# A change to a kernel

A Trainium2 kernel in raw Bass. Each change is traced through the code before it is run; then its result is given, and at the end why.

## The inputs

From the reference program:

~~~python
kernel_name = 'mk_seq_preln_d1_jaxref_r4_102af7'
~~~

The reference program's inputs, by name, type and shape:

~~~text
L0_attn_x: float32 [8, 512, 256]
L0_attn_qkv_w: float32 [768, 256]
L0_attn_out_w: float32 [256, 256]
L0_ffn_w1_w: float32 [1024, 256]
L0_ffn_w1_s: float32 [1024]
L0_ffn_w2_w: float32 [1024, 256]
L0_ffn_w2_s: float32 [1024]
L0_ffn_h1_w: float32 [1024, 1024]
L0_ffn_h1_s: float32 [1024]
L0_ffn_h2_w: float32 [1024, 1024]
L0_ffn_h2_s: float32 [1024]
L0_ffn_w3_w: float32 [256, 1024]
L0_ffn_w3_s: float32 [256]
~~~

## The kernel

This version passes the check below. Parts that the changes do not touch are left out, as marked.

~~~python
import concourse.bass as bass
from concourse import mybir
from contextlib import ExitStack
F32 = mybir.dt.float32
F32R = mybir.dt.float32r
U16 = mybir.dt.uint16
I32 = mybir.dt.int32
ALU = mybir.AluOpType
ACT = mybir.ActivationFunctionType
AX = mybir.AxisListType
P = 128
NB, SEQ, EMB = 8, 512, 256
HEADS, HD = 16, 16
HID = 1024
NT = SEQ // P
NF = EMB // P
NH = HID // P
HPT = P // HD
NGLOB = 4
SCALE = HD ** -0.5
LN_EPS = 1e-5
FAR_OFF = 3.0e38
UH = 4
UNITS = NT * HEADS // UH
GROUPS = HEADS // UH
LATER = UNITS - GROUPS
FAR = UNITS - 2 * GROUPS
KEYS = 2 * P
COLS = KEYS + NGLOB
SM_RING = 3
STAT_RING = 4
PARTS = 4
PAIRS = HEADS // 2
SPLIT_SCALE = (-SCALE, 1.0)
Q_PARTS, K_PARTS = (0, 0, 1, 1), (2, 3, 2, 3)
SAVES = PARTS
LOADS = 2 * NF
T_LAG, PV_LAG = 2, 3
HALVES = 2 * UNITS
GATED = 2 * NH
DEEP = 2 * NH
HALF = SEQ // 2
STEPS = UNITS + NT
SLOTS, SLOT = NH, HID
H1_AT, H2_AT, DN_AT, UP_AT = 0, NH, 2 * NH, 2 * NH + 2
CHUNKS = UP_AT + 4
DN_SLOTS, UP_SLOTS = (0, 1), (2, 3, 4, 5)
FIRST = {0: H1_AT, 1: H1_AT + 1, 2: UP_AT, 3: UP_AT + 1, 4: UP_AT + 2, 5: UP_AT + 3, 6: H1_AT + 6, 7: H1_AT + 7}
STAGED = [n for n in range(CHUNKS) if n not in FIRST.values()]
CHECKS = CHUNKS // 2
CHECK_AT = 4
DOWN_BANKS = (2, 3, 0, 1)
GELU_TILES = ((0, 4), (4, 6), (6, 7), (7, 8))
BEFORE = ("t0", "t1", "qk0", "qk1", "qk2", "qk3", "gs", "vg")
ROUND = ("t0", "t1", "qk0", "qk1", "qk2", "qk3", "o0", "gs", "o1", "pg0", "o2", "n0", "pg1", "n1", "n2", "o3",
         "vg", "n3")
LN1_STEPS, QK_STEP, GS_STEP = (1, 2), 3, 8
def wait(engine, semaphore, value):
    if value > 0:
        engine.wait_ge(semaphore, value)
def layer_kernel(nc, x, qkvT, outT, ffn_w, ffn_s, s3row, rope, mask, small, out):
    x_v = x.rearrange("b (t p) e -> b p t e", p=P)
    out_v = out.rearrange("b (t p) e -> b t p e", p=P)
    qk_scratch = [[nc.dram_tensor(f"qk_scratch{c % 2}{f}", (2, PAIRS // NF, P, SEQ), F32, kind="Internal").ap()
                   for f in range(NF)] for c in range(2)]
    w_scratch = nc.dram_tensor("w_scratch", (P, CHUNKS * SLOT), F32, kind="Internal").ap()
    W_UP, W_H1 = 0, 2 * NF * HID
    W_H2 = W_H1 + NH * HID
    W_DN = W_H2 + NH * HID
    def chunk_of_weights(n):
        if n < DN_AT:
            layer, m = divmod(n, NH)
            at = (W_H1, W_H2)[layer]
            return ffn_w[:, at:at + NH * HID].rearrange("p (k o) -> p k o", o=HID)[:, :, m * P:(m + 1) * P]
        if n < UP_AT:
            at = W_DN + (n - DN_AT) * SLOT
            return ffn_w[:, at:at + SLOT].rearrange("p (k o) -> p k o", o=P)
        m = 2 * (n - UP_AT)
        return ffn_w[:, W_UP:W_H1].rearrange("p (u o) -> p u o", o=HID)[:, :, m * P:(m + 2) * P]
    ctx = ExitStack()
    with ctx:
        def sem(name):
            return ctx.enter_context(nc.semaphore(name))
        base = (nc.sbuf_base + 31) // 32 * 32
        arena_bytes = (nc.sbuf_usable_end - base) // 32 * 32 - 64
        ctx.enter_context(nc.sbuf_tensor("arena", [P, arena_bytes // 4], F32))
        used = [base]
        def sb(name, shape, dt=F32, at=None):
            size = 4
            for n in shape[1:]:
                size *= n
            if at is None:
                at = used[0]
                used[0] = (at + size + 31) // 32 * 32
                assert used[0] <= base + arena_bytes, (name, used[0] - base, arena_bytes)
            return nc.alloc_sbuf_tensor_at(name, shape, dt, offset=at)
        W = sb("W", [P, SLOTS, SLOT], F32R)
# ... lines 98 to 112 left out
        Ks = sb("Ks", [P, PAIRS, SEQ], F32R)
        Qs = sb("Qs", [P, PAIRS, 2, P], F32R)
        Sm = sb("Sm", [P, SM_RING, UH, COLS])
        PT = sb("PT", [P, 2, 2, UH, P])
# ... lines 117 to 165 left out
        at = 0
# ... lines 167 to 172 left out
        assert at + UH * NGLOB + 4 * UH == small.shape[1]
        def unit_scores(n, lo=0, hi=KEYS):
            return Sm[:, n % SM_RING, :, lo:hi]
        bank = [ctx.enter_context(nc.psum_tensor(f"bank{i}", [P, 512], F32)) for i in range(8)]
        MISC = bank[6]
        consts_loaded = sem("consts_loaded")
        qkv_loaded = sem("qkv_loaded")
        attn_loaded = sem("attn_loaded")
        scratch_written = [sem(f"scratch_written{n}") for n in range(CHUNKS)]
        w_loaded = [sem(f"w_loaded{n}") for n in range(SLOTS)]
        stage_loaded = [sem(f"stage_loaded{n}") for n in range(len(STAGED) // 2)]
        x_loaded = sem("x_loaded")
        x1_loaded = sem("x1_loaded")
        y_copied = sem("y_copied")
        y_stored = sem("y_stored")
        split_saved = [[sem(f"split_saved{f}{kind}") for kind in "qk"] for f in range(NF)]
        stacked = [sem(f"stacked{t}") for t in range(NT)]
        low_added = sem("low_added")
        low_summed = sem("low_summed")
        low_found = sem("low_found")
        low_ready = sem("low_ready")
        bn1_done = sem("bn1_done")
        mv1_done = sem("mv1_done")
        ve1_done = sem("ve1_done")
        rstd1_done = sem("rstd1_done")
        xn1_done = sem("xn1_done")
        ln1_turned = sem("ln1_turned")
        xnT_done = sem("xnT_done")
        qk_done = sem("qk_done")
        cos_done = sem("cos_done")
        rot_done = sem("rot_done")
        sin_done = sem("sin_done")
# ... lines 205 to 215 left out
        v_zeroed = sem("v_zeroed")
# ... lines 217 to 221 left out
        s_done = sem("s_done")
# ... lines 223 to 257 left out
        y_done = sem("y_done")
        block = ctx.enter_context(nc.Block())
        N_CONST = 5
        def has_a(r):
            return r + 1 < NB
        def has_q(r):
            return r + 2 < NB
        def tile_at(n, lag):
            i, rest = divmod(n - lag, GROUPS)
            return i if rest == 0 and 0 <= i < NT else None
        @block.sync
        def _(sp):
            def save_split(b, f, kind):
                sp.wait_ge(split_done, 2 * NF * b + 2 * f + kind + 1)
                if b >= 2:
                    for t in range(NT):
                        sp.wait_ge(stacked[t], 16 * LOADS * (b - 1))
                rows = qk_scratch[b % 2][f][kind].rearrange("s (e a d) c -> a s e d c", e=2, a=PARTS)
                for part, source in enumerate((Q_PARTS, K_PARTS)[kind]):
                    sp.dma_start(rows[part].rearrange("s e d c -> (s e) d c"),
                                 split[:, source, :].bitcast(F32)).then_inc(split_saved[f][kind], 16)
            def load_stacks(b, t):
                if t == 0:
                    for f in range(NF):
                        for kind in range(2):
                            sp.wait_ge(split_saved[f][kind], 16 * SAVES * (b + 1))
                    wait(sp, s_done, HALVES * b)
                if t >= 2:
                    sp.wait_ge(s_done, HALVES * b + 2 * GROUPS * (t - 1))
                cols = slice(t * P, (t + 1) * P)
                for f in range(NF):
                    pairs = slice(f * PAIRS // NF, (f + 1) * PAIRS // NF)
                    for kind, dst in enumerate((Qs[:, pairs, t % 2, :], Ks[:, pairs, cols])):
                        sp.dma_start(dst.bitcast(F32),
                                     qk_scratch[b % 2][f][kind].rearrange("s p c -> p s c")[:, :, cols])\
                            .then_inc(stacked[t], 16)
            def save_weights(n):
                src = chunk_of_weights(n)
                sp.dma_start(w_scratch[:, n * SLOT:(n + 1) * SLOT].rearrange("p (k o) -> p k o", o=src.shape[2]), src)\
                    .then_inc(scratch_written[n], 16)
            def load_weights(n, slot):
                sp.wait_ge(scratch_written[n], 16)
                sp.dma_start(W[:, slot, :].bitcast(F32), w_scratch[:, n * SLOT:(n + 1) * SLOT])\
                    .then_inc(w_loaded[slot], 16)
            def stage_weights(n):
                for j in (2 * n, 2 * n + 1):
                    dst = stage_a[:, j, :] if j < 8 else stage_b[:, j - 8, :]
                    src = chunk_of_weights(STAGED[j])
                    sp.dma_start(dst.rearrange("p (k o) -> p k o", o=src.shape[2]), src)\
                        .then_inc(stage_loaded[n], 16)
            def load_x(b):
                wait(sp, rope_done, 2 * NF * b)
                sp.dma_start(x_in[:, :, :], x_v[b]).then_inc(x_loaded, 16)
            def load_x1(b):
                if b:
                    sp.wait_ge(y_copied, 16 * b)
                    sp.wait_ge(xn2_done, NT * b)
                sp.dma_start(x1[:, :, :], x_v[b]).then_inc(x1_loaded, 16)
            def store_y(b):
                for t in range(NT):
                    sp.wait_ge(y_done, NT * b + t + 1)
                    sp.dma_start(out_v[b, t], y_acc[:, t, :]).then_inc(y_stored, 16)
            def copy_x1(b):
                if b:
                    sp.wait_ge(y_stored, 16 * NT * b)
                else:
                    sp.wait_ge(low_summed, CHECKS)
                sp.wait_ge(x1_added, NT * (b + 1))
                sp.dma_start(y_acc[:, :, :], x1[:, :, :]).then_inc(y_copied, 16)
            def beside_attention(r):
                deep = max(r, 0) * DEEP
                for n in range(UNITS):
                    if r >= 0:
                        sp.wait_ge(deep_done, deep + n + 1)
                        if n < NH:
                            load_weights(H2_AT + n, n)
                        elif n - NH in DN_SLOTS:
                            load_weights(DN_AT + n - NH, n - NH)
                        elif r + 1 < NB:
                            if n - NH in UP_SLOTS:
                                load_weights(UP_AT + UP_SLOTS.index(n - NH), n - NH)
                            else:
                                load_weights(H1_AT + n - NH, n - NH)
                    if has_a(r):
                        if n == 3:
                            load_stacks(r + 1, 2)
                        if n == 7:
                            load_stacks(r + 1, 3)
                    if has_q(r):
                        if n in (4, 5, 6, 7):
                            save_split(r + 2, (n - 4) // 2, n % 2)
                        if n == 8 and r + 3 < NB:
                            load_x(r + 3)
                if has_q(r):
                    load_stacks(r + 2, 0)
                    load_stacks(r + 2, 1)
            sp.dma_start(x_in[:, :, :], x_v[0]).then_inc(x_loaded, 16)
            sp.dma_start(consts[:, :], small).then_inc(consts_loaded, 16)
            sp.dma_start(qkv_w[:, :, :], qkvT).then_inc(qkv_loaded, 16)
            sp.dma_start(cos_sin[:, :, :], rope).then_inc(attn_loaded, 16)
            sp.dma_start(msk[:, :, :], mask).then_inc(attn_loaded, 16)
            sp.dma_start(out_w[:, :, :], outT).then_inc(attn_loaded, 16)
            sp.dma_start(scales[:, :, :], ffn_s).then_inc(attn_loaded, 16)
            sp.dma_start(s3[:, :], s3row.broadcast_to([P, EMB])).then_inc(attn_loaded, 16)
            load_x1(0)
            for n in range(3):
                stage_weights(n)
            for f in range(NF):
                for kind in range(2):
                    save_split(0, f, kind)
            load_x(1)
            load_stacks(0, 0)
            load_stacks(0, 1)
            for slot in range(SLOTS):
                save_weights(FIRST[slot])
            for n in range(3, len(STAGED) // 2):
                stage_weights(n)
            for slot in range(SLOTS):
                load_weights(FIRST[slot], slot)
            beside_attention(-1)
            for n in STAGED:
                save_weights(n)
            for r in range(NB):
                if r:
                    sp.wait_ge(down_done, NT * r)
                    for slot in DN_SLOTS:
                        load_weights(H1_AT + slot, slot)
                    store_y(r - 1)
# ... lines 386 to 395 left out
        def _(pe):
            def misc_free(r, name):
# ... lines 398 to 411 left out
                done, count = {
                    "t": (xnT_done, NF * b + i + 1), "q": (rot_done, 2 * NF * b + i + 1), "g": (gs_kept, b + 1),
                    "v": (vg_kept, b + 1), "o": (x1_added, NT * a + i + 1), "p": (glob_kept, 2 * a + i + 1),
                    "n": (x2lo_done, NT * a + i + 1)}[name[0]]
                wait(pe, done, count)
            def ln1_transposes(r, half):
                b = r + 2
                misc_free(r, f"t{half}")
                for t in (2 * half, 2 * half + 1):
                    pe.wait_ge(xn1_done, NT * b + t + 1)
                    for f in range(NF):
                        mm = nc.tensor.transpose(MISC[:, f * 2 * P + t % 2 * P:f * 2 * P + (t % 2 + 1) * P],
                                                 x_in[:, t, f * P:(f + 1) * P], ident)
                mm.then_inc(ln1_turned, 1)
            def qk_projection(r, n):
                b, f, kind = r + 2, n // 2, n % 2
                misc_free(r, f"qk{n}")
                if n == 0:
                    pe.wait_ge(xnT_done, NF * (b + 1))
                col = kind * EMB + f * P
                for kk in range(NF):
                    mm = nc.tensor.matmul(MISC[:, :], qkv_w[:, kk, col:col + P], xnT[:, kk, :],
                                          start=(kk == 0), stop=(kk == NF - 1))
                mm.then_inc(qk_done, 1)
            def global_scores(r):
                b = r + 2
                misc_free(r, "gs")
                pe.wait_ge(kg_done, b + 1)
                for i in range(2):
                    for f in range(NF):
                        col = (i * NF + f) * HPT * NGLOB
                        mm = nc.tensor.matmul(MISC[:, col:col + HPT * NGLOB], q[:, f, (i + 2) * P:(i + 3) * P],
                                              Kg[:, f, :, :].rearrange("p h j -> p (h j)"), start=True, stop=True)
                mm.then_inc(g_done, 1)
            def v_projection(r):
                b = r + 2
                for t in range(NT):
                    if t < 2:
                        wait(pe, (prev_kept, cur_kept)[t], (LATER, UNITS)[t] * (b - 1))
                    else:
                        pe.wait_ge(v_kept, 2 * NT * b + 2 * (t - 1))
                    for kk in range(NF):
                        mm = nc.tensor.matmul(bank[4 + t % 2][:, 0:EMB], xnT[:, kk, t * P:(t + 1) * P],
                                              qkv_w[:, kk, 2 * EMB:3 * EMB], start=(kk == 0), stop=(kk == NF - 1))
                    mm.then_inc(v_done, 1)
                misc_free(r, "vg")
                pe.wait_ge(xg_done, b + 1)
                for kk in range(NF):
                    mm = nc.tensor.matmul(MISC[0:HEADS * NGLOB, 0:EMB],
                                          xnG[:, kk, :, :].rearrange("p h j -> p (h j)"),
                                          qkv_w[:, kk, 2 * EMB:3 * EMB], start=(kk == 0), stop=(kk == NF - 1))
                mm.then_inc(vg_done, 1)
            def scores(a, n):
                i, g = n // GROUPS, n % GROUPS
                if g == 0:
                    pe.wait_ge(stacked[i], 16 * LOADS * (a + 1))
                if n:
                    pe.wait_ge(s_free, HALVES * a + 2 * n)
                elif a:
                    pe.wait_ge(mul_done, GATED * a)
                lo = 0 if i else P
                for half in range(2):
                    for c2 in range(2):
                        rows = slice(half * PARTS * HD, (half + 1) * PARTS * HD)
                        pair = g * UH // 2 + c2
                        mm = nc.tensor.matmul(bank[2 + half][:, c2 * KEYS + lo:(c2 + 1) * KEYS],
                                              Qs[rows, pair, i % 2, :],
                                              Ks[rows, pair, i * P + lo - P:(i + 1) * P], start=True, stop=True)
                    mm.then_inc(s_done, 1)
            def turn_cur(a, n):
                pe.wait_ge(exp_done, UNITS * a + n + 1)
                if n:
                    pe.wait_ge(cur_kept, UNITS * a + n)
                else:
                    pe.wait_ge(v_kept, 2 * NT * (a + 1))
                for c in range(UH):
                    mm = nc.tensor.transpose(bank[5][:, c * P:(c + 1) * P], unit_scores(n, P)[:, c, :], ident)
                mm.then_inc(cur_turned, 1)
            def turn_prev(a, n):
                if n < GROUPS:
                    return
                wait(pe, prev_kept, LATER * a + n - GROUPS)
                for c in range(UH):
                    mm = nc.tensor.transpose(bank[4][:, c * P:(c + 1) * P], Sm[:, n % SM_RING, c, 0:P], ident)
                mm.then_inc(prev_turned, 1)
            def turn_globals(r, i):
                a = r + 1
                misc_free(r, f"pg{i}")
                pe.wait_ge(pg_done, FAR * a + GROUPS * (i + 1))
                nc.tensor.transpose(MISC[0:HEADS * NGLOB, 0:P], Pg[:, i, :, :, :, :].rearrange("p f c u j -> p (f c u j)"),
                                    ident).then_inc(glob_turned, 1)
            def weighted_values(a, n):
# ... lines 504 to 506 left out
                if i:
                    pe.wait_ge(prev_kept, LATER * a + n - GROUPS + 1)
                if g == 0:
                    wait(pe, pv_kept, NT * a + i)
                out = bank[7][:, f * P:(f + 1) * P]
                v = (v_even, v_odd)[g % 2]
# ... lines 513 to 532 left out
            def out_projection(r, i):
                a = r + 1
                misc_free(r, f"o{i}")
                pe.wait_ge(pv_kept, NT * a + i + 1)
                for f in range(NF):
                    mm = nc.tensor.matmul(MISC[:, 0:EMB], featT[:, f, i * P:(i + 1) * P], out_w[:, f, :],
                                          start=(f == 0), stop=(f == NF - 1))
                mm.then_inc(o_done, 1)
            def ln2_transposes(r, i):
                a = r + 1
                misc_free(r, f"n{i}")
                pe.wait_ge(xn2_done, NT * a + i + 1)
                for f in range(NF):
                    mm = nc.tensor.transpose(MISC[:, f * P:(f + 1) * P], xn2[:, i, f * P:(f + 1) * P], ident)
                mm.then_inc(ln2_turned, 1)
            def gated_tile(r, s, general):
                half, m = s // NH, s % NH
                if s < 4:
                    if r:
                        pe.wait_ge(y_done, NT * (r - 1) + s + 1)
                    elif s == 0:
                        pe.wait_ge(s_free, HALVES)
                else:
                    pe.wait_ge(mul_done, GATED * r + s - 3)
                if m == 0:
                    pe.wait_ge(x2lo_done, NT * r + NT // 2 * (half + 1))
                slot = UP_SLOTS[m // 2]
                if half == 0 and m % 2 == 0:
# ... lines 561 to 602 left out
            def down_tile(r, t, general):
                if t < 2:
                    if has_a(r):
                        pe.wait_ge(s_free, HALVES * (r + 2))
                    else:
                        pe.wait_ge(mul_done, GATED * (r + 1))
# ... lines 609 to 663 left out
            def beside_attention(r, general):
                for n in range(STEPS):
                    step(r, n, general)
                if has_q(r):
                    v_projection(r)
# ... lines 669 to 683 left out
            def rounds(general):
                for r in range(NB):
                    for s in range(GATED):
                        if s == 3:
                            ln2_transposes(r - 1, NT - 1)
                        gated_tile(r, s, general)
                    beside_attention(r, general)
# ... lines 691 to 695 left out
        def _(act):
            def keep_xnT(r, half):
                act.wait_ge(ln1_turned, NF * (r + 2) + half + 1)
                nc.scalar.copy(xnT[:, :, half * HALF:(half + 1) * HALF],
                               MISC[:, :].rearrange("p (f q) -> p f q", f=NF)).then_inc(xnT_done, 1)
            def split_hi(r, n):
                b, f, kind = r + 2, n // 2, n % 2
                act.wait_ge(rope_done, 2 * NF * b + n + 1)
                wait(act, split_saved[1 - f][kind], 16 * SAVES * (b + f))
                nc.scalar.activation(split[:, 2 * kind, :], (q, k)[kind][:, f, :], ACT.Copy,
                                     scale=SPLIT_SCALE[kind]).then_inc(qkhi_done, 1)
            def keep_v(r):
                b = r + 2
                if b:
                    act.wait_ge(pv_done, UNITS * b)
                else:
                    act.wait_ge(v_zeroed, 2)
                for t in range(NT):
                    act.wait_ge(v_done, NT * b + t + 1)
                    for unit, v in enumerate((v_even, v_odd)):
                        half = lambda tile: tile.rearrange("p (c u d) -> p c u d", u=2, d=HD)[:, :, unit, :]
                        nc.scalar.copy(half(v[:, t, :]), half(bank[4 + t % 2][:, 0:EMB])).then_inc(v_kept, 1)
            def exponentials(a, n):
                i, g, r = n // GROUPS, n % GROUPS, n % STAT_RING
                c0, c1 = (0 if i else P), (COLS if i > 1 else KEYS)
                act.wait_ge(s_free, HALVES * a + 2 * n + 2)
                if i > 1:
                    act.wait_ge(gs_placed, FAR * a + n - 2 * GROUPS + 1)
# ... lines 724 to 731 left out
            def keep_prev(a, n):
                act.wait_ge(prev_turned, LATER * a + n - GROUPS + 1)
                wait(act, pv_done, UNITS * a + n - 1)
                nc.scalar.copy(PT[:, n % 2, 0, :, :].rearrange("p c q -> p (c q)"), bank[4][:, :])\
                    .then_inc(prev_kept, 1)
            def keep_globals(a, i):
                act.wait_ge(glob_turned, 2 * a + i + 1)
                wait(act, pv_done, UNITS * a + (3 * GROUPS if i else 0))
                nc.scalar.copy(PgT[:, :], MISC[0:HEADS * NGLOB, 0:P]).then_inc(glob_kept, 1)
            def gelu(r, layer, part):
                m0, m1 = GELU_TILES[part]
                sums, full, hi = ((b_sum, b_act, b_hi), (a_sum, a_act, a_hi))[layer]
                act.wait_ge(sum_kept, DEEP * r + NH * layer + m1)
                nc.scalar.activation(full[:, m0:m1, :], sums[:, m0:m1, :], ACT.Gelu)
                nc.scalar.activation(hi[:, m0:m1, :], sums[:, m0:m1, :], ACT.Gelu).then_inc(gelu_done, 1)
            def keep_x2hi(a, i):
                act.wait_ge(ln2_turned, NT * a + i + 1)
                nc.scalar.copy(x2_hi[:, :, i * P:(i + 1) * P],
                               MISC[:, 0:EMB].rearrange("p (f q) -> p f q", f=NF)).then_inc(x2hi_done, 1)
# ... lines 751 to 764 left out
            CHECK_ORDER = [*range(SLOTS // 2, CHECKS), *range(SLOTS // 2)]
            def gated(r):
                def up_hi(s):
                    half, m = s // NH, s % NH
                    cols = slice(half * HALF, (half + 1) * HALF)
                    act.wait_ge(mul_done, GATED * r + s + 1)
                    nc.scalar.copy(a_hi[:, m, cols], a_act[:, m, cols]).then_inc(uphi_done, 1)
                for s in range(GATED):
                    act.wait_ge(gated_done, GATED * r + s + 1)
# ... lines 774 to 782 left out
            def beside_attention(r):
                a, with_a, with_q, with_f = r + 1, has_a(r), has_q(r), r >= 0
                for n in range(STEPS):
                    if with_q and n - 1 in LN1_STEPS:
                        keep_xnT(r, n - 1 - LN1_STEPS[0])
                    if with_q and 0 <= n - QK_STEP - 2 < 2 * NF:
                        split_hi(r, n - QK_STEP - 2)
                    if with_f and n in (NH, 2 * NH):
                        gelu(r, n // NH - 1, 3)
                    if with_a:
                        if n == 14:
                            keep_globals(a, 0)
                        if n < UNITS:
                            exponentials(a, n)
                        if GROUPS <= n - T_LAG < UNITS:
                            keep_prev(a, n - T_LAG)
                        if n == UNITS:
                            keep_x2hi(a, 0)
                        if n == UNITS + 1:
                            keep_globals(a, 1)
                        if n in (UNITS + 2, UNITS + 3):
                            keep_x2hi(a, n - UNITS - 1)
                    if with_f and n % NH == 4 and n < 2 * NH:
                        gelu(r, n // NH, 0)
                    if with_f and n % NH == 6 and n < 2 * NH:
                        gelu(r, n // NH, 1)
                    if with_f and n % NH == 7 and n < 2 * NH:
                        gelu(r, n // NH, 2)
                    if r == -1 and 0 <= n - CHECK_AT < CHECKS:
                        check_weights(CHECK_ORDER[n - CHECK_AT])
                if with_q:
                    keep_v(r)
# ... lines 815 to 825 left out
        def _(dve):
            def ln1_stats(b, t):
                if t == 0:
                    dve.wait_ge(x_loaded, 16 * (b + 1))
                nc.vector.bn_stats(bn1[:, t, :], x_in[:, t, :]).then_inc(bn1_done, 1)
                dve.wait_ge(bn1_done, NT * b + t + 1)
                nc.vector.bn_aggr(mv1[:, t, :], bn1[:, t, :]).then_inc(mv1_done, 1)
            def ln1_apply(b, t):
                dve.wait_ge(rstd1_done, NT * b + t + 1)
                nc.vector.tensor_scalar(x_in[:, t, :], x_in[:, t, :], mv1[:, t, 0:1], rstd1[:, t:t + 1],
                                        ALU.subtract, ALU.mult).then_inc(xn1_done, 1)
            def rotary(b, n):
                dst = (q, k)[n % 2][:, n // 2, :]
                dve.wait_ge(qk_done, 2 * NF * b + n + 1)
                if n >= 2:
                    dve.wait_ge(rope_done, 2 * NF * b + n - 1)
                nc.vector.tensor_tensor(dst, MISC[:, :], cos_sin[:, 0, :], ALU.mult).then_inc(cos_done, 1)
                nc.vector.stream_shuffle(rot[:, n % 2, :], MISC[:, :], [p ^ 1 for p in range(32)])\
                    .then_inc(rot_done, 1)
            def split_lo(b, n):
                f, kind = n // 2, n % 2
                dve.wait_ge(qkhi_done, 2 * NF * b + n + 1)
                nc.vector.scalar_tensor_tensor(split[:, 2 * kind + 1, :], (q, k)[kind][:, f, :], SPLIT_SCALE[kind],
                                               split[:, 2 * kind, :].bitcast(F32), ALU.mult, ALU.subtract)\
                    .then_inc(split_done, 1)
            def global_keys(b):
                dve.wait_ge(rope_done, 2 * NF * (b + 1))
                nc.vector.tensor_tensor(
                    Kg[:, :, :, :], k[:, :, 0:NGLOB].unsqueeze(2).broadcast_to([P, NF, HPT, NGLOB]),
                    headmask.unsqueeze(1).unsqueeze(3).broadcast_to([P, NF, HPT, NGLOB]), ALU.mult).then_inc(kg_done, 1)
            def keep_global_scores(b):
                dve.wait_ge(g_done, b + 1)
                wait(dve, gs_current, b)
                nc.vector.tensor_copy(Gs_next[:, :, :, :].rearrange("p i h j -> p (i h j)"),
                                      MISC[:, 0:2 * HEADS * NGLOB]).then_inc(gs_kept, 1)
                dve.wait_ge(gs_kept, b + 1)
                nc.vector.tensor_reduce(gmin_next[:, :, :].rearrange("p i h -> p (i h)"),
                                        Gs_next[:, :, :, :].rearrange("p i h j -> p (i h) j"),
                                        AX.X, ALU.min).then_inc(gmin_done, 1)
            def take_global_min(b):
                dve.wait_ge(gmin_done, b + 1)
                nc.vector.tensor_copy(gmin[:, :, :], gmin_next[:, :, :]).then_inc(gmin_current, 1)
            def keep_vg(b):
                dve.wait_ge(vg_done, b + 1)
                if b == 0:
                    dve.wait_ge(mask_made, 1)
                nc.vector.tensor_tensor(
                    Vg[:, :].rearrange("p (h d) -> p h d", d=HD),
                    MISC[0:HEADS * NGLOB, 0:EMB].rearrange("p (h d) -> p h d", d=HD),
                    vg_mask[:, :].unsqueeze(2).broadcast_to([HEADS * NGLOB, HEADS, HD]), ALU.mult).then_inc(vg_kept, 1)
            def masked_min(a, n):
                i, g, r = n // GROUPS, n % GROUPS, n % STAT_RING
                lo = 0 if i else P
                if n >= GROUPS + SM_RING:
                    dve.wait_ge(prev_turned, LATER * a + n - SM_RING - GROUPS + 1)
                elif n >= SM_RING:
                    dve.wait_ge(cur_turned, UNITS * a + n - SM_RING + 1)
                if n == 2 * GROUPS:
                    dve.wait_ge(gmin_current, a + 1)
                for half in range(2):
                    dve.wait_ge(s_done, HALVES * a + 2 * n + half + 1)
                    for c2 in range(2):
                        c = 2 * c2 + half
# ... lines 889 to 895 left out
            def inverse_sums(a, i):
                dve.wait_ge(exp_done, UNITS * a + GROUPS * (i + 1))
                wait(dve, rinv_spread, NT * a + i)
                nc.vector.reciprocal(rinv[:, :], rowsum[:, i % 2, :]).then_inc(rinv_done, 1)
            def keep_cur(a, n):
                dve.wait_ge(cur_turned, UNITS * a + n + 1)
                wait(dve, pv_done, UNITS * a + n - 1)
                nc.vector.tensor_copy(PT[:, n % 2, 1, :, :].rearrange("p c q -> p (c q)"), bank[5][:, :])\
                    .then_inc(cur_kept, 1)
            def keep_heads(a, i):
                dve.wait_ge(pv_done, UNITS * a + GROUPS * (i + 1))
                nc.vector.tensor_copy(inv_sum[:, :], bank[7][:, EMB:2 * EMB]).then_inc(inv_done, 1)
                dve.wait_ge(inv_done, NT * a + i + 1)
                nc.vector.tensor_tensor(featT[:, :, i * P:(i + 1) * P],
                                        bank[7][:, 0:EMB].rearrange("p (f q) -> p f q", f=NF),
                                        inv_sum[:, :].rearrange("p (f q) -> p f q", f=NF), ALU.mult)\
                    .then_inc(pv_kept, 1)
            def residual(a, i):
                dve.wait_ge(o_done, NT * a + i + 1)
                if i == 0:
                    dve.wait_ge(x1_loaded, 16 * (a + 1))
                nc.vector.tensor_tensor(x1[:, i, :], x1[:, i, :], MISC[:, 0:EMB], ALU.add).then_inc(x1_added, 1)
                dve.wait_ge(x1_added, NT * a + i + 1)
                nc.vector.bn_stats(bn2[:, i, :], x1[:, i, :]).then_inc(bn2_done, 1)
                dve.wait_ge(bn2_done, NT * a + i + 1)
                nc.vector.bn_aggr(mv2[:, i, :], bn2[:, i, :]).then_inc(mv2_done, 1)
            def ln2_apply(a, i):
                dve.wait_ge(rstd2_done, NT * a + i + 1)
                nc.vector.tensor_scalar(xn2[:, i, :], x1[:, i, :], mv2[:, i, 0:1], rstd2[:, i:i + 1],
                                        ALU.subtract, ALU.mult).then_inc(xn2_done, 1)
            def keep_x2lo(a, i):
                dve.wait_ge(x2hi_done, NT * a + i + 1)
                nc.vector.tensor_tensor(
                    x2_lo[:, :, i * P:(i + 1) * P], MISC[:, 0:EMB].rearrange("p (f q) -> p f q", f=NF),
                    x2_hi[:, :, i * P:(i + 1) * P].bitcast(F32), ALU.subtract).then_inc(x2lo_done, 1)
            def keep_sum(r, n):
                layer, m = n // NH, n % NH
                dve.wait_ge(deep_done, DEEP * r + n + 1)
                nc.vector.tensor_scalar((b_sum, a_sum)[layer][:, m, :], bank[n % 2][:, :],
                                        scales[:, 2 + layer, m:m + 1], None, ALU.mult).then_inc(sum_kept, 1)
            def finish_y(r, t):
                ps = bank[DOWN_BANKS[t]][:, 0:EMB]
                dve.wait_ge(down_done, NT * r + t + 1)
                nc.vector.tensor_tensor(ps, ps, s3[:, :], ALU.mult).then_inc(down_scaled, 1)
                if t == 0:
                    dve.wait_ge(y_copied, 16 * (r + 1))
                dve.wait_ge(down_scaled, NT * r + t + 1)
                nc.vector.tensor_tensor(y_acc[:, t, :], y_acc[:, t, :], ps, ALU.add).then_inc(y_done, 1)
            def low_bits():
                dve.wait_ge(low_summed, CHECKS)
                nc.vector.tensor_reduce(low_all[:, :], low_sum[:, :], AX.X, ALU.max).then_inc(low_found, 1)
                dve.wait_ge(low_added, 1)
                nc.vector.tensor_scalar(low_int[:, :], bank[0][0:1, 0:1], 0.0, None, ALU.is_lt).then_inc(low_ready, 1)
            def gated(r):
                for s in range(GATED):
                    half, m = s // NH, s % NH
                    if s == 2:
                        ln2_apply(r, NT - 1)
                    dve.wait_ge(silu_done, GATED * r + s + 1)
                    nc.vector.scalar_tensor_tensor(a_act[:, m, half * HALF:(half + 1) * HALF],
                                                   bank[DOWN_BANKS[s % 4]][:, HALF:SEQ], scales[:, 1, m:m + 1],
                                                   silu[:, s % 4, :], ALU.mult, ALU.mult).then_inc(mul_done, 1)
                    if s == 2:
                        keep_x2lo(r, NT - 1)
            def beside_attention(r):
                a, b, with_a, with_q, with_f = r + 1, r + 2, has_a(r), has_q(r), r >= 0
                for n in range(STEPS):
                    if with_f and 0 <= n - 1 < DEEP:
                        keep_sum(r, n - 1)
                    if with_q and 0 <= n - QK_STEP - 1 < 2 * NF:
                        rotary(b, n - QK_STEP - 1)
                    if with_q and n == GS_STEP + 1:
                        keep_global_scores(b)
                    if with_a:
                        if (i := tile_at(n, 7)) is not None:
                            keep_heads(a, i)
                        if n == UNITS + 1:
                            inverse_sums(a, NT - 1)
                        if n < UNITS:
                            masked_min(a, n)
                        if 0 <= n - T_LAG < UNITS:
                            keep_cur(a, n - T_LAG)
                        if n < UNITS and (i := tile_at(n, 5)) is not None:
                            inverse_sums(a, i)
                        if (i := tile_at(n, 8)) is not None:
                            residual(a, i)
                        if n == UNITS:
                            keep_x2lo(a, 0)
                        if n == UNITS + 1:
                            ln2_apply(a, 2)
                        if n in (UNITS + 2, UNITS + 3):
                            keep_x2lo(a, n - UNITS - 1)
                    if with_f and 0 <= n - DEEP - 1 < NT:
                        finish_y(r, n - DEEP - 1)
                    if with_q:
                        if n == 0:
                            for t in range(NT):
                                ln1_stats(b, t)
                        if n == 1:
                            for t in range(NT):
                                ln1_apply(b, t)
                        if 0 <= n - QK_STEP - 2 < 2 * NF:
                            split_lo(b, n - QK_STEP - 2)
                        if n == GS_STEP:
                            global_keys(b)
                        if n == UNITS:
                            take_global_min(b)
                if with_a:
                    residual(a, NT - 1)
                if with_f:
                    finish_y(r, NT - 1)
                if with_q:
                    keep_vg(b)
# ... lines 1009 to 1031 left out
        def _(pool):
            def rsqrt(b, t, mv, ve, rstd, stats, ve_done, done):
                pool.wait_ge(stats, NT * b + t + 1)
                nc.gpsimd.tensor_scalar(ve[:, t:t + 1], mv[:, t, 1:2], LN_EPS, None, ALU.add).then_inc(ve_done, 1)
                pool.wait_ge(ve_done, NT * b + t + 1)
                nc.gpsimd.tensor_tensor(rstd[:, t:t + 1], ve[:, t:t + 1], minus_half, ALU.pow).then_inc(done, 1)
            def ln1(b):
                for t in range(NT):
                    rsqrt(b, t, mv1, ve1, rstd1, mv1_done, ve1_done, rstd1_done)
            def spread_first(b):
                pool.wait_ge(xnT_done, NF * b + 1)
                wait(pool, vg_done, b)
                nc.gpsimd.tensor_copy(xnG[:, :, :, :], xnT[:, :, 0:NGLOB].unsqueeze(2).broadcast_to([P, NF, HEADS, NGLOB]))\
                    .then_inc(xg_done, 1)
            def rotary(b, n):
                dst = (q, k)[n % 2][:, n // 2, :]
                pool.wait_ge(rot_done, 2 * NF * b + n + 1)
                nc.gpsimd.tensor_tensor(rot[:, n % 2, :], rot[:, n % 2, :], cos_sin[:, 1, :], ALU.mult)\
                    .then_inc(sin_done, 1)
                pool.wait_ge(sin_done, 2 * NF * b + n + 1)
                pool.wait_ge(cos_done, 2 * NF * b + n + 1)
                nc.gpsimd.tensor_tensor(dst, dst, rot[:, n % 2, :], ALU.add).then_inc(rope_done, 1)
            def take_global_scores(b):
                pool.wait_ge(gs_kept, b + 1)
                wait(pool, gs_placed, FAR * b)
                nc.gpsimd.tensor_copy(Gs[:, :, :, :].rearrange("p i h j -> p (i h j)"),
                                      Gs_next[:, :, :, :].rearrange("p i h j -> p (i h j)")).then_inc(gs_current, 1)
            def spread_rinv(a, i):
                pool.wait_ge(rinv_done, NT * a + i + 1)
                wait(pool, pv_done, UNITS * a + GROUPS * i)
                nc.gpsimd.tensor_copy(rinv_wide[:, :, :], rinv[:, :].unsqueeze(2).broadcast_to([P, HEADS, HD]))\
                    .then_inc(rinv_spread, 1)
            def place_global(a, n):
                i, g, m = n // GROUPS, n % GROUPS, n - SM_RING
                if n == 2 * GROUPS:
                    pool.wait_ge(gs_current, a + 1)
                if m >= 2 * GROUPS:
                    pool.wait_ge(pg_done, FAR * a + m - 2 * GROUPS + 1)
                elif a:
                    pool.wait_ge(pg_done, FAR * a)
                nc.gpsimd.tensor_copy(unit_scores(n, KEYS, COLS), Gs[:, i - 2, g * UH:(g + 1) * UH, :])\
                    .then_inc(gs_placed, 1)
            def pack_global(a, n):
                i, g = n // GROUPS, n % GROUPS
                pool.wait_ge(exp_done, UNITS * a + n + 1)
                if g == 0:
                    wait(pool, glob_turned, 2 * (a - 1) + i - 1)
                nc.gpsimd.tensor_copy(Pg[:, i - 2, g // 2, :, g % 2, :], Sm[:, n % SM_RING, :, KEYS:COLS])\
                    .then_inc(pg_done, 1)
            def ln2(a, i):
                rsqrt(a, i, mv2, ve2, rstd2, mv2_done, ve2_done, rstd2_done)
                if i >= NT - 2:
                    return
                pool.wait_ge(rstd2_done, NT * a + i + 1)
                if i == 0 and a + 1 < NB:
                    pool.wait_ge(split_done, 2 * NF * (a + 2))
                    pool.wait_ge(kg_done, a + 2)
                nc.gpsimd.tensor_scalar(xn2[:, i, :], x1[:, i, :], mv2[:, i, 0:1], rstd2[:, i:i + 1],
                                        ALU.subtract, ALU.mult).then_inc(xn2_done, 1)
            def deep_lo(r, layer, part):
                hi, lo, full = ((b_hi, b_lo, b_act), (a_hi, a_lo, a_act))[layer]
                pool.wait_ge(gelu_done, 2 * len(GELU_TILES) * r + len(GELU_TILES) * layer + part + 1)
                for m in range(*GELU_TILES[part]):
                    nc.gpsimd.tensor_tensor(lo[:, m, :], full[:, m, :], hi[:, m, :].bitcast(F32), ALU.subtract)\
                        .then_inc(deep_split, 1)
            def gated(r):
                ln2(r, NT - 1)
                for s in range(GATED):
                    half, m = s // NH, s % NH
                    cols = slice(half * HALF, (half + 1) * HALF)
                    pool.wait_ge(uphi_done, GATED * r + s + 1)
                    nc.gpsimd.tensor_tensor(a_lo[:, m, cols], a_act[:, m, cols], a_hi[:, m, cols].bitcast(F32),
                                            ALU.subtract).then_inc(up_split, 1)
            def beside_attention(r):
                a, b, with_a, with_q, with_f = r + 1, r + 2, has_a(r), has_q(r), r >= 0
                for n in range(STEPS):
                    if with_f and n in (NH, 2 * NH):
                        deep_lo(r, n // NH - 1, 2)
                        deep_lo(r, n // NH - 1, 3)
                    if with_a:
                        if 2 * GROUPS <= n + 1 < UNITS:
                            place_global(a, n + 1)
                        if (i := tile_at(n, 5)) is not None:
                            spread_rinv(a, i)
                        if n < UNITS + 1 and (i := tile_at(n, 8)) is not None:
                            ln2(a, i)
                    if with_q and n == 0:
                        ln1(b)
                    if with_q and n == QK_STEP:
                        spread_first(b)
                    if with_q and 0 <= n - QK_STEP - 1 < 2 * NF:
                        rotary(b, n - QK_STEP - 1)
                    if with_f and n % NH == 5 and n < 2 * NH:
                        deep_lo(r, n // NH, 0)
                    if with_f and n % NH == 6 and n < 2 * NH:
                        deep_lo(r, n // NH, 1)
                    if with_a and 2 * GROUPS <= n - 1 < UNITS:
                        pack_global(a, n - 1)
                    if with_q and n == UNITS:
                        take_global_scores(b)
            for unit, v in enumerate((v_odd, v_even)):
                nc.gpsimd.memset(v[:, :, :].rearrange("p t (c u d) -> p (t c) u d", u=2, d=HD)[:, :, unit, :], 0.0)\
                    .then_inc(v_zeroed, 1)
            pool.wait_ge(consts_loaded, 16)
            ln1(0)
            spread_first(0)
            pool.wait_ge(attn_loaded, 16 * N_CONST)
            for n in range(2 * NF):
                rotary(0, n)
            take_global_scores(0)
            beside_attention(-1)
            for r in range(NB):
                gated(r)
                beside_attention(r)
def rope_tables(np):
    inv_freq = (np.float32(1.0) / np.float32(10000.0)
                ** (np.arange(0, HD, 2, dtype=np.float32) / np.float32(HD))).astype(np.float32)
    freqs = np.outer(np.arange(SEQ, dtype=np.float32), inv_freq).astype(np.float32)
    emb = np.concatenate([freqs, freqs], -1)
    sign = np.where(np.arange(HD) % 2 == 0, -1.0, 1.0).astype(np.float32)
    cos = np.tile(np.cos(emb).T, (HPT, 1))
    sin = np.tile((np.sin(emb) * sign).T, (HPT, 1))
    return np.ascontiguousarray(np.stack([cos, sin], 1).astype(np.float32))
def masks(np):
    qi, kj = np.arange(P)[:, None], np.arange(P)[None, :]
    before, own = np.where(kj >= qi, 0.0, FAR_OFF), np.where(kj <= qi, 0.0, FAR_OFF)
    before_1 = np.where((kj >= qi) | (kj < NGLOB), 0.0, FAR_OFF)
    window = np.stack([np.concatenate([before, own], 1), np.concatenate([before_1, own], 1)], 1).astype(np.float32)
    rows = np.arange(P)
# ... lines 1161 to 1163 left out
    pick[:NGLOB] = np.tile(np.eye(NGLOB, dtype=np.float32), (1, UH))
# ... lines 1165 to 1170 left out
def kernel(**inputs):
# ... lines 1172 to 1175 left out
    def tiled(a):
        return np.ascontiguousarray(a.reshape(-1, P, a.shape[-1]).transpose(1, 0, 2))
# ... lines 1178 to 1191 left out
    for name, a in arrays.items():
        feed[f"in_{name}"] = np.ascontiguousarray(a)
        args.append(nc.dram_tensor(f"in_{name}", a.shape, mybir.dt.from_np(a.dtype), kind="ExternalInput").ap())
    args.append(nc.dram_tensor("y", (NB, SEQ, EMB), F32, kind="ExternalOutput").ap())
# ... lines 1196 to 1199 left out
~~~

## The check

Each version is built for the chip and then run in the instruction-level simulator with its race detector on. The run must end, and the outputs must be finite and agree with the reference within bounds. A version can fail by a data race, a semaphore race, a deadlock, NaN or inf, wrong values, a read of memory that it has not written, or a refusal by the build. The simulator fills memory that was never written with NaN and refuses most reads of bytes that still belong to an earlier tile.

## Change 1, to the kernel above

~~~diff
--- before.py
+++ after.py
@@ -34,7 +34,6 @@
 SPLIT_SCALE = (-SCALE, 1.0)
 Q_PARTS, K_PARTS = (0, 0, 1, 1), (2, 3, 2, 3)
 SAVES = PARTS
-LOADS = 2 * NF
 T_LAG, PV_LAG = 2, 3
 HALVES = 2 * UNITS
 GATED = 2 * NH
@@ -186,7 +185,9 @@
         y_copied = sem("y_copied")
         y_stored = sem("y_stored")
         split_saved = [[sem(f"split_saved{f}{kind}") for kind in "qk"] for f in range(NF)]
-        stacked = [sem(f"stacked{t}") for t in range(NT)]
+        q_zeroed = sem("q_zeroed")
+        q_stacked = [sem(f"q_stacked{f}") for f in range(NF)]
+        k_stacked = [sem(f"k_stacked{f}") for f in range(NF)]
         low_added = sem("low_added")
         low_summed = sem("low_summed")
         low_found = sem("low_found")
@@ -270,27 +271,34 @@
             def save_split(b, f, kind):
                 sp.wait_ge(split_done, 2 * NF * b + 2 * f + kind + 1)
                 if b >= 2:
-                    for t in range(NT):
-                        sp.wait_ge(stacked[t], 16 * LOADS * (b - 1))
+                    if kind:
+                        sp.wait_ge(k_stacked[f], 16 * (b - 1))
+                    else:
+                        sp.wait_ge(q_stacked[f], 32 * NT * (b - 1))
                 rows = qk_scratch[b % 2][f][kind].rearrange("s (e a d) c -> a s e d c", e=2, a=PARTS)
                 for part, source in enumerate((Q_PARTS, K_PARTS)[kind]):
                     sp.dma_start(rows[part].rearrange("s e d c -> (s e) d c"),
                                  split[:, source, :].bitcast(F32)).then_inc(split_saved[f][kind], 16)
-            def load_stacks(b, t):
+            def load_queries(b, t, f):
                 if t == 0:
-                    for f in range(NF):
-                        for kind in range(2):
-                            sp.wait_ge(split_saved[f][kind], 16 * SAVES * (b + 1))
-                    wait(sp, s_done, HALVES * b)
-                if t >= 2:
-                    sp.wait_ge(s_done, HALVES * b + 2 * GROUPS * (t - 1))
-                cols = slice(t * P, (t + 1) * P)
+                    sp.wait_ge(split_saved[f][0], 16 * SAVES * (b + 1))
+                used = UNITS * b + GROUPS * (t - 1) + GROUPS // NF * (f + 1)
+                wait(sp, s_done, 2 * used)
+                pairs = slice(f * PAIRS // NF, (f + 1) * PAIRS // NF)
+                for half in range(2):
+                    rows = slice(half * PARTS * HD, (half + 1) * PARTS * HD)
+                    sp.dma_start(Qs[rows, pairs, half, :].bitcast(F32),
+                                 qk_scratch[b % 2][f][0].rearrange("s p c -> p s c")[rows, :, t * P:(t + 1) * P])\
+                        .then_inc(q_stacked[f], 16)
+            def load_keys(b, f):
+                sp.wait_ge(split_saved[f][1], 16 * SAVES * (b + 1))
+                wait(sp, s_done, HALVES * b)
+                sp.dma_start(Ks[:, f * PAIRS // NF:(f + 1) * PAIRS // NF, :].bitcast(F32),
+                             qk_scratch[b % 2][f][1].rearrange("s p c -> p s c")).then_inc(k_stacked[f], 16)
+            def load_first_stacks(b):
                 for f in range(NF):
-                    pairs = slice(f * PAIRS // NF, (f + 1) * PAIRS // NF)
-                    for kind, dst in enumerate((Qs[:, pairs, t % 2, :], Ks[:, pairs, cols])):
-                        sp.dma_start(dst.bitcast(F32),
-                                     qk_scratch[b % 2][f][kind].rearrange("s p c -> p s c")[:, :, cols])\
-                            .then_inc(stacked[t], 16)
+                    load_queries(b, 0, f)
+                    load_keys(b, f)
             def save_weights(n):
                 src = chunk_of_weights(n)
                 sp.dma_start(w_scratch[:, n * SLOT:(n + 1) * SLOT].rearrange("p (k o) -> p k o", o=src.shape[2]), src)\
@@ -327,6 +335,8 @@
             def beside_attention(r):
                 deep = max(r, 0) * DEEP
                 for n in range(UNITS):
+                    if has_a(r) and n % 2 and n < LATER:
+                        load_queries(r + 1, n // GROUPS + 1, n % GROUPS // 2)
                     if r >= 0:
                         sp.wait_ge(deep_done, deep + n + 1)
                         if n < NH:
@@ -338,19 +348,13 @@
                                 load_weights(UP_AT + UP_SLOTS.index(n - NH), n - NH)
                             else:
                                 load_weights(H1_AT + n - NH, n - NH)
-                    if has_a(r):
-                        if n == 3:
-                            load_stacks(r + 1, 2)
-                        if n == 7:
-                            load_stacks(r + 1, 3)
                     if has_q(r):
                         if n in (4, 5, 6, 7):
                             save_split(r + 2, (n - 4) // 2, n % 2)
                         if n == 8 and r + 3 < NB:
                             load_x(r + 3)
                 if has_q(r):
-                    load_stacks(r + 2, 0)
-                    load_stacks(r + 2, 1)
+                    load_first_stacks(r + 2)
             sp.dma_start(x_in[:, :, :], x_v[0]).then_inc(x_loaded, 16)
             sp.dma_start(consts[:, :], small).then_inc(consts_loaded, 16)
             sp.dma_start(qkv_w[:, :, :], qkvT).then_inc(qkv_loaded, 16)
@@ -366,8 +370,7 @@
                 for kind in range(2):
                     save_split(0, f, kind)
             load_x(1)
-            load_stacks(0, 0)
-            load_stacks(0, 1)
+            load_first_stacks(0)
             for slot in range(SLOTS):
                 save_weights(FIRST[slot])
             for n in range(3, len(STAGED) // 2):
@@ -463,8 +466,12 @@
                 mm.then_inc(vg_done, 1)
             def scores(a, n):
                 i, g = n // GROUPS, n % GROUPS
-                if g == 0:
-                    pe.wait_ge(stacked[i], 16 * LOADS * (a + 1))
+                if g % 2 == 0:
+                    pe.wait_ge(q_stacked[g // 2], 32 * (NT * a + i + 1))
+                    if i == 0:
+                        pe.wait_ge(k_stacked[g // 2], 16 * (a + 1))
+                if a == 0 and n == 0:
+                    pe.wait_ge(q_zeroed, 2)
                 if n:
                     pe.wait_ge(s_free, HALVES * a + 2 * n)
                 elif a:
@@ -472,11 +479,10 @@
                 lo = 0 if i else P
                 for half in range(2):
                     for c2 in range(2):
-                        rows = slice(half * PARTS * HD, (half + 1) * PARTS * HD)
                         pair = g * UH // 2 + c2
                         mm = nc.tensor.matmul(bank[2 + half][:, c2 * KEYS + lo:(c2 + 1) * KEYS],
-                                              Qs[rows, pair, i % 2, :],
-                                              Ks[rows, pair, i * P + lo - P:(i + 1) * P], start=True, stop=True)
+                                              Qs[:, pair, half, :],
+                                              Ks[:, pair, i * P + lo - P:(i + 1) * P], start=True, stop=True)
                     mm.then_inc(s_done, 1)
             def turn_cur(a, n):
                 pe.wait_ge(exp_done, UNITS * a + n + 1)
@@ -1132,6 +1138,9 @@
             for unit, v in enumerate((v_odd, v_even)):
                 nc.gpsimd.memset(v[:, :, :].rearrange("p t (c u d) -> p (t c) u d", u=2, d=HD)[:, :, unit, :], 0.0)\
                     .then_inc(v_zeroed, 1)
+            for half in range(2):
+                rows = slice((1 - half) * PARTS * HD, (2 - half) * PARTS * HD)
+                nc.gpsimd.memset(Qs[rows, :, half, :].bitcast(F32), 0.0).then_inc(q_zeroed, 1)
             pool.wait_ge(consts_loaded, 16)
             ln1(0)
             spread_first(0)
~~~

### Trace

1. Hunks in order.
- `LOADS` removed.
- `stacked[t]` (4 semaphores) replaced by `q_zeroed`, `q_stacked[f]`, `k_stacked[f]` (5).
- `save_split`: the scratch-reuse wait is now per kind and f.
- `load_stacks` replaced by `load_queries` (two 64-partition DMAs into `Qs[rows, pairs, half, :]`), `load_keys` (all 512 columns of `Ks`) and `load_first_stacks`.
- Sync `beside_attention`: `load_queries` at odd n < 12; old loads at n = 3, 7 removed; tail calls `load_first_stacks(r + 2)`.
- Prologue: `load_first_stacks(0)`.
- `scores`: new waits; operands span 128 partitions, `Qs[:, pair, half, :]`.
- GpSimd: two memsets zero the other 64 rows of each `half` slot of `Qs`.

2. Constants. NT = 4, NF = 2, UNITS = 16, GROUPS = 4, LATER = 12, HALVES = 32, PAIRS = 8, `PARTS * HD` = 64. `LOADS` had its uses in `save_split` and `scores`; both are replaced. No tile grows.

3. Arithmetic. Before: rows 0..63 of Q against rows 0..63 of K for half 0, rows 64..127 for half 1. After: `Qs[:, pair, 0, :]` holds Q rows 0..63 and zeros in 64..127, since the memset for half 0 takes `slice(64, 128)`. For half 1 the memset takes `slice(0, 64)` and the DMA fills 64..127. All 128 rows of `Ks` are loaded finite data, so zero rows add zero. The product equals the old one. Outputs stay in `bank[2 + half]`, same columns.

4. Which tile is loaded when. In `beside_attention(r)`, a = r + 1: n = 1, 3 give t = 1, f = 0, 1; n = 5, 7 give t = 2; n = 9, 11 give t = 3. Tile 0 comes from `load_first_stacks`. Each call adds 32 to `q_stacked[f]`, four calls per batch: 128 per batch and f. `scores` uses `pair = 2g + c2`, so g = 0, 1 read pairs 0..3 (f = 0), g = 2, 3 read pairs 4..7 (f = 1), matching `g // 2`.

5. Can a query load overwrite `Qs` under a reader? `used = 16b + 4(t - 1) + 2(f + 1)`. For b = 0, t = 1, f = 0: used = 2, wait `s_done >= 4`, units 0 and 1 complete, the readers of pairs 0..3 of tile 0. For f = 1: used = 4. For b = 0, t = 3, f = 1: used = 12, units up to 11. For b = 1, t = 0, f = 0: used = 14, units 12, 13 of batch 0; f = 1: 16. For b = 7, t = 3, f = 1: used = 124, wait 248 of a final 256. For b = 0, t = 0: -4 and 0, skipped by `wait`. The Trainium skill's TensorE page states that matmuls complete in program order, so the increment on the last matmul covers both. Closed by `wait(sp, s_done, 2 * used)`.

6. Can `pe.wait_ge(q_stacked[f], 32 * (NT * a + i + 1))` be met by other increments? The load for tile i + 1 is issued only after `s_done` counts units of tile i that come after this wait. So at the wait only loads up to tile i exist, and the value is their full total: 32 at a = 0, i = 0; 1024 at a = 7, i = 3. The same holds for `k_stacked`: the load for batch a + 1 waits `s_done >= 32(a + 1)`. In `save_split(b)`, `q_stacked[f] >= 128(b - 1)` needs all of batch b - 2. It is issued in round r = b - 2, where batch b - 1 tiles are already in flight, but the sync engine has passed `s_done` waits of batch b - 1, which follow the tensor engine's waits on all earlier totals. The reuse of `qk_scratch[b % 2]` is therefore ordered after the old reads have landed; `k_stacked[f] >= 16(b - 1)` is met likewise.

7. `Ks` overwrite: `wait(sp, s_done, HALVES * b)` covers all scores of batch b - 1. The source is covered by `split_saved[f][1] >= 64(b + 1)`. Query loads with t > 0 follow the t = 0 wait on `split_saved[f][0]` on the same sequencer.

8. Deadlock? At sync step n = 1 the wait is for scores of units 0, 1; tensor step 4 needs that load. At n = 3 sync has waited `deep_done` up to deep + 3 and needs unit 3; unit 6 needs the load. At n = 9: needs units up to 9, and unit 12 needs it; between lie `save_split` at n = 4..7, whose `split_done` comes from vector steps 5..8. The load at n = 5 (needed by unit 8) follows `save_split` n = 4 (vector step 5). The load at n = 7 (unit 10) follows `save_split` n = 6 (vector step 7). The load at n = 9 follows `load_x` at n = 8, needing `rope_done` from step 7. Each producer lies at least two steps before the consumer. `step` is left out, so the position of the deep tiles is not shown. No cycle appears in the printed lines.

9. The memsets against the DMAs into `Qs`. No direct wait joins them. Half 0 slot: DMA partitions 0..63, memset 64..127; half 1 slot the reverse. The bytes are disjoint. The reader is held by `pe.wait_ge(q_zeroed, 2)`, the full count of two increments. Neighbours on GpSimd are the `v` memsets and `ln1(0)`, neither touching `Qs`. Start partitions are 64 and 0, dtype float32.

10. Is `Qs` aliased with another tile during the prologue? It is declared `Qs = sb("Qs", [P, PAIRS, 2, P], F32R)` with no `at`, so it owns its bytes unless a later tile is placed on it. The declarations of `stage_a` and `stage_b` are left out. The printed order bears on it: `load_stacks(0, 0)` wrote all of slot 0 before the later `stage_weights(n)` calls with no wait between, and scores ran in round -1 while `check_weights` read the stages, so a stage on `Qs` would have corrupted batch 0. The zeros persist for all batches.

11. Operand legality. The float32r matmul now takes a 128 by 128 stationary operand and 128 or 256 moving columns. The DMA shapes agree: 64 by 4 by 128 on both sides, 512-byte runs; keys 128 by 4 by 512. The memset writes a float32r tile through `.bitcast(F32)` from a compute engine. The DMAs use this view, but every printed compute write of a float32r tile (`split`, `x2_hi`, `x2_lo`, `a_hi`, `a_lo`, `hi`, `lo`) uses the tile's own dtype. Whether the build refuses a float32 compute write that feeds a float32r matmul, the Trainium skill does not say. This stays open as a possible refusal, and no printed line decides it.

12. Weighing. No race, miscount or cycle follows from the printed lines. The riskiest new access is the reload of the single-buffered `Qs` between tiles, closed by `wait(sp, s_done, 2 * used)` and the `q_stacked` wait. The open point is the float32 memset of step 11, possible but not shown. The version is expected to pass.

Verdict before the run: it passes the check (chance of passing: 70 in 100).

### Result

The version failed with a data race.

~~~text
RaceCondition: Serialization hazard (Pool instruction with Q7 core 4 writing SBUF partitions 64-79 then Pool instruction with Q7 core 0 writing SBUF partitions 64-79): the earlier instruction is Pool instruction #6 and engine Pool is only synchronized with Pool instructions through #4 when the current instruction issues; two Q7 cores both reading, or both writing, the same 16 SBUF partitions at the same time can corrupt data and hang the Pool engine (seen on trn2 hardware). Make the Pool engine wait for the earlier instruction's completion before it issues the current one.
Earlier instruction:
I-22191 :  PL Memset out=[dt.float32@v_even_77_set+16:[[1024, 128], [32, 32], [1, 16]]] mode=Const constant=0  update:S[v_zeroed]++1
Current instruction:
I-22192 :  PL Memset out=[dt.float32@Qs_64_set+131072:[[2048, 64], [256, 8], [1, 128]]] mode=Const constant=0  update:S[q_zeroed]++1
~~~

## Trying a fix

The message names the `v_even` memset on 128 partitions, then the `Qs` memset for `half` 0, whose offset 131072 is 64 * 2048, so it covers partitions 64-127. Q7 cores count from an operand's start partition: core 4 of the first and core 0 of the second both write 64-79. Pool is synchronized only through #4, the `v_even` memset is #6, and no wait separates them. The added partial-range memsets set this off. `ln1(0)` repeats the slip: its `ve` write spans partitions 0-127, so core 4 can meet core 0 of the first `Qs` memset; `consts_loaded` and `mv1_done` cover neither memset. Pool must wait for `v_zeroed` at 2 before the loop and `q_zeroed` at 2 after it. Between the two `Qs` memsets the partitions are disjoint, so no wait is needed there.

~~~diff
--- before.py
+++ after.py
@@ -1139,7 +1139,9 @@
                 nc.gpsimd.memset(v[:, :, :].rearrange("p t (c u d) -> p (t c) u d", u=2, d=HD)[:, :, unit, :], 0.0)\
                     .then_inc(v_zeroed, 1)
+            pool.wait_ge(v_zeroed, 2)
             for half in range(2):
                 rows = slice((1 - half) * PARTS * HD, (2 - half) * PARTS * HD)
                 nc.gpsimd.memset(Qs[rows, :, half, :].bitcast(F32), 0.0).then_inc(q_zeroed, 1)
+            pool.wait_ge(q_zeroed, 2)
             pool.wait_ge(consts_loaded, 16)
             ln1(0)
~~~

Both waits ask for the full count of increments that Pool's own earlier memsets supply, so neither can deadlock, and they separate the changed core mapping from the full-range instructions on both sides. No semaphore or tile is added. The remaining risks are a fault hidden behind this early stop, such as the float32 zeroing of a float32r tile, or an unordered count among the new stack semaphores. The printed waits appear to order those counts, so passing is likely. Chance of passing: 84 in 100.

The patched version passed the check.

The run confirms that the two waits together pass and that the float32 zeroing is accepted; it was not run on a chip. Both waits went in together, so the second is not proven needed; by the core count it keeps the `half` 0 memset apart from `ln1(0)`. The patch cures the fault. It gives up overlap between the `v` memsets and the `Qs` memsets, and between the `Qs` memsets and `ln1(0)`; the change stays whole.

## Why change 1 failed

The deciding rule comes from the message: two Q7 cores may not both write, or both read, the same 16 partitions at once, even in different tiles. The Trainium skill's "GPSIMD Engine Reference" adds that consecutive Pool instructions are no barrier between cores.

Before the change the two `v` memsets stood without a wait too, but both span 128 partitions from partition 0, so each partition kept its core. On trn2 the collision has been seen to corrupt data and hang the engine; whether the cores meet depends on timing.

The trace in hindsight. Step 9 stopped short after lines that are true in themselves: "Neighbours on GpSimd are the `v` memsets and `ln1(0)`, neither touching `Qs`. Start partitions are 64 and 0". It tested overlap of bytes only and assumed that GpSimd instructions on different tiles need no ordering. The missing question was which Q7 core serves each group of 16 partitions in each neighbour; both start partitions were in hand.

Step 12 carries the error on with "No race, miscount or cycle follows from the printed lines". Steps 4 to 8 hold. The open point of step 11, the `.bitcast(F32)` memset, stands unchanged in the patched version and was not refused.

To carry over. When a change adds a GpSimd compute instruction, compare the start partition and range of its operands with those of the GpSimd compute instructions before and after it, whatever tiles they use. Where two of them both write, or both read, the same partitions from different starts, check that GpSimd waits for the earlier one's completion before it issues the later one.
